# Raw Bass DLRM tower: the batch-tile pipeline from gathered-vector transposes through the pairwise dot products to the first dense layer, reordered around a late group of features

A Trainium2 kernel in raw Bass, reviewed for correctness before it was run.

## The reference

~~~python
import numpy as np
import jax
import jax.numpy as jnp
def _softmax(x, axis=-1):
    return jax.nn.softmax(x, axis=axis)
def _gelu(x):
    return jax.nn.gelu(x, approximate=True)
def _silu(x):
    return jax.nn.silu(x)
def _sigmoid(x):
    return jax.nn.sigmoid(x)
def _layernorm(x, axis=-1, eps=1e-05):
    m = jnp.mean(x, axis=axis, keepdims=True)
    v = jnp.var(x, axis=axis, keepdims=True)
    return (x - m) / jnp.sqrt(v + eps)
def _scatter_add(tgt, idx, src, axis=0):
    return tgt.at[idx].add(src)
def _segment_sum(src, seg, n):
    return jax.ops.segment_sum(src, seg, n)
kernel_name = 'mk_dlrm_tower_d1_rec_r8_61515e'
def setup_inputs(seed: int=0):
    np.random.seed(seed)
    _w = jnp.asarray
    def _rec_inputs():
        import jax
        import jax.numpy as jnp
        _tk = jax.random.key(seed)
        ids = jnp.stack([jax.random.randint(jax.random.fold_in(_tk, 200 + f), (512,), 0, v, jnp.int32) for f, v in enumerate([1000, 1250, 125000, 12500, 1250, 1250, 1250, 1250, 1250, 1000, 1250, 12500, 1000, 1250, 12500, 12500, 1000, 1000, 12500, 1000, 12500, 12500, 1000, 12500, 1250, 1000])], axis=1)
        tbl_0 = 0.05 * jax.random.normal(jax.random.fold_in(_tk, 500 + 0), (1000, 128), jnp.float32)
        tbl_1 = 0.05 * jax.random.normal(jax.random.fold_in(_tk, 500 + 1), (1250, 128), jnp.float32)
        tbl_2 = 0.05 * jax.random.normal(jax.random.fold_in(_tk, 500 + 2), (125000, 128), jnp.float32)
        tbl_3 = 0.05 * jax.random.normal(jax.random.fold_in(_tk, 500 + 3), (12500, 128), jnp.float32)
        tbl_4 = 0.05 * jax.random.normal(jax.random.fold_in(_tk, 500 + 4), (1250, 128), jnp.float32)
        tbl_5 = 0.05 * jax.random.normal(jax.random.fold_in(_tk, 500 + 5), (1250, 128), jnp.float32)
        tbl_6 = 0.05 * jax.random.normal(jax.random.fold_in(_tk, 500 + 6), (1250, 128), jnp.float32)
        tbl_7 = 0.05 * jax.random.normal(jax.random.fold_in(_tk, 500 + 7), (1250, 128), jnp.float32)
        tbl_8 = 0.05 * jax.random.normal(jax.random.fold_in(_tk, 500 + 8), (1250, 128), jnp.float32)
        tbl_9 = 0.05 * jax.random.normal(jax.random.fold_in(_tk, 500 + 9), (1000, 128), jnp.float32)
        tbl_10 = 0.05 * jax.random.normal(jax.random.fold_in(_tk, 500 + 10), (1250, 128), jnp.float32)
        tbl_11 = 0.05 * jax.random.normal(jax.random.fold_in(_tk, 500 + 11), (12500, 128), jnp.float32)
        tbl_12 = 0.05 * jax.random.normal(jax.random.fold_in(_tk, 500 + 12), (1000, 128), jnp.float32)
        tbl_13 = 0.05 * jax.random.normal(jax.random.fold_in(_tk, 500 + 13), (1250, 128), jnp.float32)
        tbl_14 = 0.05 * jax.random.normal(jax.random.fold_in(_tk, 500 + 14), (12500, 128), jnp.float32)
        tbl_15 = 0.05 * jax.random.normal(jax.random.fold_in(_tk, 500 + 15), (12500, 128), jnp.float32)
        tbl_16 = 0.05 * jax.random.normal(jax.random.fold_in(_tk, 500 + 16), (1000, 128), jnp.float32)
        tbl_17 = 0.05 * jax.random.normal(jax.random.fold_in(_tk, 500 + 17), (1000, 128), jnp.float32)
        tbl_18 = 0.05 * jax.random.normal(jax.random.fold_in(_tk, 500 + 18), (12500, 128), jnp.float32)
        tbl_19 = 0.05 * jax.random.normal(jax.random.fold_in(_tk, 500 + 19), (1000, 128), jnp.float32)
        tbl_20 = 0.05 * jax.random.normal(jax.random.fold_in(_tk, 500 + 20), (12500, 128), jnp.float32)
        tbl_21 = 0.05 * jax.random.normal(jax.random.fold_in(_tk, 500 + 21), (12500, 128), jnp.float32)
        tbl_22 = 0.05 * jax.random.normal(jax.random.fold_in(_tk, 500 + 22), (1000, 128), jnp.float32)
        tbl_23 = 0.05 * jax.random.normal(jax.random.fold_in(_tk, 500 + 23), (12500, 128), jnp.float32)
        tbl_24 = 0.05 * jax.random.normal(jax.random.fold_in(_tk, 500 + 24), (1250, 128), jnp.float32)
        tbl_25 = 0.05 * jax.random.normal(jax.random.fold_in(_tk, 500 + 25), (1000, 128), jnp.float32)
        _rk = jax.random.fold_in(_tk, 7)
        r_dense_proj = -0.000520686 + 1.00062 * jax.random.normal(jax.random.fold_in(_rk, 101), (512, 128), jnp.float32)
        W_top1 = 0.0405887 * jax.random.normal(jax.random.fold_in(_tk, 801), (607, 512), jnp.float32)
        W_top2 = 0.0441942 * jax.random.normal(jax.random.fold_in(_tk, 802), (512, 256), jnp.float32)
        W_top3 = 0.0625 * jax.random.normal(jax.random.fold_in(_tk, 803), (256, 1), jnp.float32)
        b_top1 = jnp.zeros((512,), jnp.float32)
        b_top2 = jnp.zeros((256,), jnp.float32)
        return (r_dense_proj, ids, tbl_0, tbl_1, tbl_2, tbl_3, tbl_4, tbl_5, tbl_6, tbl_7, tbl_8, tbl_9, tbl_10, tbl_11, tbl_12, tbl_13, tbl_14, tbl_15, tbl_16, tbl_17, tbl_18, tbl_19, tbl_20, tbl_21, tbl_22, tbl_23, tbl_24, tbl_25, W_top1, b_top1, W_top2, b_top2, W_top3)
    r_dense_proj, ids, tbl_0, tbl_1, tbl_2, tbl_3, tbl_4, tbl_5, tbl_6, tbl_7, tbl_8, tbl_9, tbl_10, tbl_11, tbl_12, tbl_13, tbl_14, tbl_15, tbl_16, tbl_17, tbl_18, tbl_19, tbl_20, tbl_21, tbl_22, tbl_23, tbl_24, tbl_25, W_top1, b_top1, W_top2, b_top2, W_top3 = _rec_inputs()
    def _L0_rec_setup():
        import jax, jax.numpy as jnp
        import numpy as np
        key = jax.random.key(seed)
        k1, k2 = jax.random.split(key)
        B, N_SPARSE, D = (2048, 26, 128)
        dense_proj = jax.random.normal(k1, (B, D), dtype=jnp.float32)
        sparse_embs = jax.random.normal(k2, (B, N_SPARSE, D), dtype=jnp.float32)
        return {'dense_proj': dense_proj, 'sparse_embs': sparse_embs}
    _L0_rec_all = _L0_rec_setup()
    _L0_rec_in = {k: v for k, v in _L0_rec_all.items() if k in ()}
    del _L0_rec_all
    return {'r_dense_proj': r_dense_proj, 'ids': ids, 'tbl_0': tbl_0, 'tbl_1': tbl_1, 'tbl_2': tbl_2, 'tbl_3': tbl_3, 'tbl_4': tbl_4, 'tbl_5': tbl_5, 'tbl_6': tbl_6, 'tbl_7': tbl_7, 'tbl_8': tbl_8, 'tbl_9': tbl_9, 'tbl_10': tbl_10, 'tbl_11': tbl_11, 'tbl_12': tbl_12, 'tbl_13': tbl_13, 'tbl_14': tbl_14, 'tbl_15': tbl_15, 'tbl_16': tbl_16, 'tbl_17': tbl_17, 'tbl_18': tbl_18, 'tbl_19': tbl_19, 'tbl_20': tbl_20, 'tbl_21': tbl_21, 'tbl_22': tbl_22, 'tbl_23': tbl_23, 'tbl_24': tbl_24, 'tbl_25': tbl_25, 'W_top1': W_top1, 'b_top1': b_top1, 'W_top2': W_top2, 'b_top2': b_top2, 'W_top3': W_top3}
def reference(r_dense_proj, ids, tbl_0, tbl_1, tbl_2, tbl_3, tbl_4, tbl_5, tbl_6, tbl_7, tbl_8, tbl_9, tbl_10, tbl_11, tbl_12, tbl_13, tbl_14, tbl_15, tbl_16, tbl_17, tbl_18, tbl_19, tbl_20, tbl_21, tbl_22, tbl_23, tbl_24, tbl_25, W_top1, b_top1, W_top2, b_top2, W_top3):
    import jax
    import jax.numpy as jnp
    def _L0_rec_ref(dense_proj, sparse_embs):
        import jax, jax.numpy as jnp
        import numpy as np
        all_vecs = jnp.concatenate([dense_proj[:, None, :], sparse_embs], axis=1)
        n = all_vecs.shape[1]
        interactions = jnp.einsum('bnd,bmd->bnm', all_vecs, all_vecs)
        rows, cols = np.triu_indices(n, k=1)
        interact_flat = interactions[:, rows, cols]
        return jnp.concatenate([dense_proj, interact_flat], axis=1)
    e = jnp.stack([tbl_0[ids[:, 0]], tbl_1[ids[:, 1]], tbl_2[ids[:, 2]], tbl_3[ids[:, 3]], tbl_4[ids[:, 4]], tbl_5[ids[:, 5]], tbl_6[ids[:, 6]], tbl_7[ids[:, 7]], tbl_8[ids[:, 8]], tbl_9[ids[:, 9]], tbl_10[ids[:, 10]], tbl_11[ids[:, 11]], tbl_12[ids[:, 12]], tbl_13[ids[:, 13]], tbl_14[ids[:, 14]], tbl_15[ids[:, 15]], tbl_16[ids[:, 16]], tbl_17[ids[:, 17]], tbl_18[ids[:, 18]], tbl_19[ids[:, 19]], tbl_20[ids[:, 20]], tbl_21[ids[:, 21]], tbl_22[ids[:, 22]], tbl_23[ids[:, 23]], tbl_24[ids[:, 24]], tbl_25[ids[:, 25]]], axis=1)
    z = _L0_rec_ref(r_dense_proj, e)
    z = z.reshape(z.shape[0], -1)
    h = jnp.concatenate([z, r_dense_proj], axis=1)
    h = jnp.maximum(h @ W_top1 + b_top1, 0.0)
    h = jnp.maximum(h @ W_top2 + b_top2, 0.0)
    y = h @ W_top3
    return y
_drawn_inputs = setup_inputs
def setup_inputs(seed=0):
    import zlib
    import numpy as np
    out = dict(_drawn_inputs(seed))
    spreads = {'b_top1': (0.0, 0.1), 'b_top2': (0.0, 0.1)}
    factors = {}
    for name, (base, spread) in spreads.items():
        noise = np.random.default_rng([zlib.crc32(name.encode()), seed]).standard_normal(out[name].shape)
        drawn = base * np.exp(spread * noise) if base else spread * noise
        out[name] = jnp.asarray(drawn.astype(out[name].dtype))
    for name, factor in factors.items():
        out[name] = (out[name] * factor).astype(out[name].dtype)
    return out
~~~

## The kernel before

This version passed the check below.

~~~python
import concourse.bass as bass
from concourse import mybir
from contextlib import ExitStack
def dlrm_tower(nc, dense, ids, ids_t, tables, w1, b1, w2, b2, w3, y_out):
    fp32 = mybir.dt.float32
    bf16 = mybir.dt.bfloat16
    int32 = mybir.dt.int32
    ALU = mybir.AluOpType
    ACT = mybir.ActivationFunctionType
    P = 128
    B, D = dense.shape
    F = len(tables)
    NV = F + 1
    H1, H2 = w2.shape
    TILES = B // P
    OC1, OC2 = H1 // P, H2 // P
    PAIRS = NV * (NV - 1) // 2
    HOT = [17, 20, 23, 26]
    HOT_STEP = HOT[1] - HOT[0]
    ROWS = tables[HOT[0] - 1].shape[0]
    PC = 8
    RP = ROWS // PC
    assert all(tables[v - 1].shape[0] == ROWS for v in HOT) and RP * PC == ROWS and RP <= P and ROWS < 2 ** 15
    ORDER = [v for v in range(F, -1, -1) if v not in HOT]
    UNITS = [ORDER[i:i + 4] for i in range(0, len(ORDER), 4)]
    NU = len(UNITS)
    HEAD_UNITS = 4
    PAIR_UNITS = 2
    HEAD_AFTER = [[0], [1, 2], [3]] + [[] for _ in HOT[3:]]
    assert NU % PAIR_UNITS == 0
    def pair_columns(i):
        vs = [v for k in range(PAIR_UNITS * i, PAIR_UNITS * (i + 1)) for v in UNITS[k] if v > 0]
        return slice(min(vs) - 1, max(vs))
    SLOTS = 32
    QUAD = P // SLOTS
    CH = -(-NV // QUAD)
    SPAN = 128
    RQ = 1024 // SPAN
    FILLS = P // QUAD // RQ
    FILLED = FILLS // 2
    DVE_SAMPLES, ACT_SAMPLES = (0, 1), (2, 3)
    def pair_row(n, m):
        return D + n * NV - n * (n + 1) // 2 + m - n - 1
    ids_v = ids.rearrange("(t p) f -> t p f", p=P)
    dense_v = dense.rearrange("(t p) d -> t p d", p=P)
    ctx = ExitStack()
    with ctx:
        def sb(name, shape, dt=fp32):
            return ctx.enter_context(nc.sbuf_tensor(name, shape, dt))
        def pb(name, shape):
            return ctx.enter_context(nc.psum_tensor(name, shape, fp32))
        def sem(name):
            return ctx.enter_context(nc.semaphore(name))
        ident = sb("ident", [P, P])
        idx = sb("idx", [P, F], int32)
        vecs = sb("vecs", [P, NV, D])
        xT = sb("xT", [P, P, SLOTS])
        denseT = sb("denseT", [P, P])
        gram = sb("gram", [P, CH, P])
        w1p = sb("w1p", [P, CH, H1])
        w1d = sb("w1d", [P, 2, H1])
        w2s = sb("w2s", [P, OC1, H2])
        w3s = sb("w3s", [P, OC2])
        b1s = sb("b1s", [P, OC1])
        b2s = sb("b2s", [P, OC2])
        h1 = sb("h1", [P, OC1, P])
        h2 = sb("h2", [P, OC2, P])
        y_row = sb("y_row", [1, B])
        hot_ids = sb("hot_ids", [P, len(HOT), B], int32)
        hot_ids16 = sb("hot_ids16", [P, len(HOT), B], mybir.dt.int16)
        hot_table = sb("hot_table", [RP, len(HOT), PC, D])
        row_int = sb("row_int", [P, PC], int32)
        row_no = sb("row_no", [P, PC])
        hot_part = sb("hot_part", [RP, len(HOT), 3, PC, D], bf16)
        hot_left = sb("hot_left", [RP, 2, PC, D])
        one_hot = sb("one_hot", [RP, len(HOT), PC, B], bf16)
        zero = sb("zero", [P, 1])
        hotT = sb("hotT", [P, B, len(HOT)])
        ps_t = [pb(f"ps_t{i}", [P, 4, P]) for i in range(2)]
        ps_g = [pb(f"ps_g{i}", [P, RQ, SPAN]) for i in range(2)]
        ps_m = [pb(f"ps_m{i}", [P, 4, P]) for i in range(2)]
        ps_h1 = [ps_m[o // 2][:, o % 2, :] for o in range(OC1)]
        ps_h2 = [ps_g[o][:, 0, :] for o in range(OC2)]
        ps_y = ps_m[0][0:1, 2, :]
        ps_hot = [ps_g[j // 2][:, j % 2 * 4:j % 2 * 4 + 4, :].rearrange("p a b -> p (a b)") for j in range(len(HOT))]
        w1p_zeroed = sem("w1p_zeroed")
        xT_zeroed = sem("xT_zeroed")
        ident_zero = sem("ident_zero")
        ident_ready = sem("ident_ready")
        rows_counted = sem("rows_counted")
        row_no_ready = sem("row_no_ready")
        hot_ids16_ready = sem("hot_ids16_ready")
        idx_in = [sem(f"idx_in{i}") for i in range(NU // PAIR_UNITS)]
        dense_in = sem("dense_in")
        gathers_begun = sem("gathers_begun")
        gathered = [sem(f"gathered{k}") for k in range(NU)]
        hot_ids_in = [sem(f"hot_ids_in{j}") for j in range(len(HOT))]
        hot_table_in = [sem(f"hot_table_in{j}") for j in range(len(HOT))]
        part_hi = sem("part_hi")
        part_left = sem("part_left")
        part_mid = sem("part_mid")
        part_lo = sem("part_lo")
        zero_ready = sem("zero_ready")
        one_hot_ready = sem("one_hot_ready")
        hot_sums = sem("hot_sums")
        hot_moved = sem("hot_moved")
        hot_placed = sem("hot_placed")
        w1d_in = sem("w1d_in")
        w1d_added = sem("w1d_added")
        denseT_ready = sem("denseT_ready")
        w1p_in = sem("w1p_in")
        w2_in = sem("w2_in")
        bias_in = sem("bias_in")
        transposed = sem("transposed")
        xT_dve = sem("xT_dve")
        xT_act = sem("xT_act")
        dots = [sem(f"dots{r}") for r in range(2)]
        gram_dve = [sem(f"gram_dve{r}") for r in range(2)]
        gram_act = [sem(f"gram_act{r}") for r in range(2)]
        h1_sums = [sem(f"h1_sums{i}") for i in range(2)]
        h1_dve = sem("h1_dve")
        h1_act = sem("h1_act")
        h2_sums = [sem(f"h2_sums{o}") for o in range(2)]
        h2_dve = sem("h2_dve")
        h2_act = sem("h2_act")
        y_sums = sem("y_sums")
        y_copied = sem("y_copied")
        y_stored = sem("y_stored")
        def evacuate_unit(copy, k):
            vs = UNITS[k]
            a = 0
            while a < len(vs):
                e = a + 1
                while e < len(vs) and vs[e] == vs[e - 1] - 1:
                    e += 1
                lo = len(vs) - e
                src = ps_t[k % 2][:, lo:lo + e - a, :].rearrange("p v b -> p b v")
                last = copy(xT[:, :, vs[e - 1]:vs[a] + 1], src)
                a = e
            return last
        def evacuate_gram(copy, i, samples):
            for s in samples:
                own = ps_g[i % 2][SLOTS * s:SLOTS * (s + 1), :, 0:QUAD * QUAD * CH]
                own = own.rearrange("p q (s c g) -> p s g c q", s=QUAD, g=QUAD)[:, s]
                for g in range(QUAD):
                    dst = gram[SLOTS * g:SLOTS * (g + 1), :, i * RQ * QUAD:(i + 1) * RQ * QUAD]
                    dst = dst.rearrange("p c (q s) -> p s c q", s=QUAD)[:, s]
                    last = copy(dst, own[:, g])
            return last
        def wait(eng, signal, value):
            if not isinstance(value, int) or value > 0:
                eng.wait_ge(signal, value)
        block = ctx.enter_context(nc.Block())
        @block.sync
        def _(sp):
            def load_idx(t, i):
                cols = pair_columns(i)
                sp.dma_start(idx[:, cols], ids_v[t][:, cols]).then_inc(idx_in[i], 16)
            def load_dense(t):
                sp.dma_start(vecs[:, 0, :], dense_v[t]).then_inc(dense_in, 16)
            load_idx(0, 0)
            for j, v in enumerate(HOT):
                sp.dma_start(hot_ids[:, j, :], ids_t[v - 1:v, :].to_broadcast([P, B])).then_inc(hot_ids_in[j], 16)
                sp.dma_start(hot_table[:, j, :, :], tables[v - 1].rearrange("(p c) d -> p c d", c=PC)
                             ).then_inc(hot_table_in[j], 16)
                if j == 0:
                    for i in range(1, NU // PAIR_UNITS):
                        load_idx(0, i)
            load_dense(0)
            sp.dma_start(w1d[:, 0, :], w1[0:D, :]).then_inc(w1d_in, 16)
            sp.dma_start(w1d[:, 1, :], w1[D + PAIRS:D + PAIRS + D, :]).then_inc(w1d_in, 16)
            with nc.allow_non_contiguous_dma(reason="biases and the last layer, once, under 2 KB each"):
                sp.dma_start(b1s[:, :], b1.rearrange("(c p) -> p c", p=P)).then_inc(bias_in, 16)
                sp.dma_start(b2s[:, :], b2.rearrange("(c p) -> p c", p=P)).then_inc(bias_in, 16)
                sp.dma_start(w2s[:, :, :], w2.rearrange("(c p) n -> p c n", p=P)).then_inc(w2_in, 16)
                sp.dma_start(w3s[:, :], w3.rearrange("(c p) o -> p (c o)", p=P)).then_inc(w2_in, 16)
            sp.wait_ge(w1p_zeroed, 1)
            for n in range(F):
                p0 = SLOTS * (n % QUAD) + n + 1
                sp.dma_start(w1p[p0:p0 + F - n, n // QUAD, :],
                             w1[pair_row(n, n + 1):pair_row(n, F) + 1, :]).then_inc(w1p_in, 16)
            for t in range(1, TILES):
                for i in range(NU // PAIR_UNITS):
                    sp.wait_ge(transposed, NU * (t - 1) + PAIR_UNITS * (i + 1))
                    load_idx(t, i)
                load_dense(t)
            sp.wait_ge(y_copied, TILES)
            sp.dma_start(y_out.rearrange("b o -> o b"), y_row[:, :]).then_inc(y_stored, 16)
            sp.wait_ge(y_stored, 16)
        @block.gpsimd
        def _(pool):
            nc.gpsimd.memset(ident[:], 0.0).then_inc(ident_zero, 1)
            nc.gpsimd.iota(row_int[:], pattern=[[1, PC]], base=0, channel_multiplier=PC).then_inc(rows_counted, 1)
            pool.wait_ge(ident_zero, 1)
            nc.gpsimd.affine_select(out=ident[:], in_=ident[:], compare_op=ALU.not_equal, fill=1.0, base=0,
                                    pattern=[[-1, P]], channel_multiplier=1).then_inc(ident_ready, 1)
            def gather_tile(t):
                for k in range(NU):
                    if k % PAIR_UNITS == 0:
                        pool.wait_ge(idx_in[k // PAIR_UNITS], 16 * (t + 1))
                        pool.sem_inc(gathers_begun, 1)
                    for v in UNITS[k]:
                        if v > 0:
                            nc.gpsimd.indirect_dma_start(
                                vecs[:, v, :], None, tables[v - 1],
                                bass.IndirectOffsetOnAxis(ap=idx[:, v - 1:v].bitcast(mybir.dt.uint32), axis=0),
                            ).then_inc(gathered[k], 16)
            gather_tile(0)
            with pool.Fori(1, TILES) as t:
                gather_tile(t)
        @block.tensor
        def _(pe):
            xT_moved = [xT_dve, xT_act]
            def look_up(j):
                pe.wait_ge(one_hot_ready, j + 1)
                for i, part_ready in enumerate((part_hi, part_mid, part_lo)):
                    pe.wait_ge(part_ready, j + 1)
                    for c in range(PC):
                        last = nc.tensor.matmul(ps_hot[j], hot_part[:, j, i, c, :], one_hot[:, j, c, :],
                                                start=(i == 0 and c == 0), stop=(i == 2 and c == PC - 1))
                last.then_inc(hot_sums, 1)
            def transpose_unit(t, k):
                pe.wait_ge(gathered[k], 16 * len([v for v in UNITS[k] if v > 0]) * (t + 1))
                if 0 in UNITS[k]:
                    pe.wait_ge(dense_in, 16 * (t + 1))
                wait(pe, xT_moved[k % 2], (NU // 2) * t + k // 2)
                for i, v in enumerate(reversed(UNITS[k])):
                    last = nc.tensor.matmul(ps_t[k % 2][:, i, :], vecs[:, v, :], ident[:], start=True, stop=True,
                                            is_transpose=True)
                last.then_inc(transposed, 1)
            def dot_products(t):
                pe.wait_ge(xT_dve, (NU // 2) * (t + 1))
                pe.wait_ge(xT_act, (NU // 2) * (t + 1))
                pe.wait_ge(hot_placed, t + 1)
                for i in range(FILLS):
                    wait(pe, gram_dve[i % 2], FILLED * t + i // 2)
                    wait(pe, gram_act[i % 2], FILLED * t + i // 2)
                    for q in range(RQ):
                        b = (i * RQ + q) * QUAD
                        m = xT[:, b:b + QUAD, :].rearrange("p b s -> p (b s)")
                        n = xT[:, b:b + QUAD, 0:CH * QUAD]
                        last = nc.tensor.matmul(ps_g[i % 2][:, q, 0:QUAD * QUAD * CH], m, n, start=True, stop=True)
                    last.then_inc(dots[i % 2], 1)
            def h1_add(w, x, start=False, stop=False):
                for o in range(OC1):
                    last = nc.tensor.matmul(ps_h1[o], w[:, o * P:(o + 1) * P], x, start=start and o % 2 == 0,
                                            stop=stop and o % 2 == 1, skip_group_check=True)
                    if stop and o % 2 == 1:
                        last.then_inc(h1_sums[o // 2], 1)
            def layer1(t):
                pe.wait_ge(w1d_added, 1)
                wait(pe, y_copied, t)
                pe.wait_ge(denseT_ready, t + 1)
                h1_add(w1d[:, 0, :], denseT[:], start=True)
                pe.wait_ge(w1p_in, 16 * F)
                for r in range(2):
                    pe.wait_ge(gram_dve[r], FILLED * (t + 1))
                    pe.wait_ge(gram_act[r], FILLED * (t + 1))
                for c in range(CH):
                    h1_add(w1p[:, c, :], gram[:, c, :], stop=(c == CH - 1))
            def layer2(t):
                pe.wait_ge(w2_in, 32)
                for c in range(OC1):
                    pe.wait_ge(h1_dve if c < 2 else h1_act, 2 * t + c % 2 + 1)
                    if c < 3:
                        for o in range(OC2):
                            nc.tensor.matmul(ps_h2[o], w2s[:, c, o * P:(o + 1) * P], h1[:, c, :],
                                             start=(c == 0), stop=False)
                    else:
                        for o in range(OC2):
                            nc.tensor.matmul(ps_h2[o], w2s[:, c, o * P:(o + 1) * P], h1[:, c, :], start=False,
                                             stop=True).then_inc(h2_sums[o], 1)
            def layer3(t):
                for c in range(OC2):
                    pe.wait_ge(h2_dve if c == 0 else h2_act, t + 1)
                    last = nc.tensor.matmul(ps_y, w3s[:, c:c + 1], h2[:, c, :], start=(c == 0), stop=(c == OC2 - 1))
                last.then_inc(y_sums, 1)
            def tile(t, then_next):
                for k in range(HEAD_UNITS, NU):
                    transpose_unit(t, k)
                dot_products(t)
                if then_next:
                    transpose_unit(t + 1, 0)
                    transpose_unit(t + 1, 1)
                layer1(t)
                if then_next:
                    transpose_unit(t + 1, 2)
                layer2(t)
                if then_next:
                    transpose_unit(t + 1, 3)
                layer3(t)
            pe.wait_ge(ident_ready, 1)
            for j in range(len(HOT)):
                look_up(j)
                for k in HEAD_AFTER[j]:
                    transpose_unit(0, k)
            tile(0, True)
            with pe.Fori(1, TILES - 1) as t:
                tile(t, True)
            tile(TILES - 1, False)
        @block.vector
        def _(dve):
            copy = nc.vector.tensor_copy
            def build_one_hot(j):
                dve.wait_ge(hot_ids_in[j], 16)
                copy(hot_ids16[:, j, :], hot_ids[:, j, :]).then_inc(hot_ids16_ready, 1)
                dve.wait_ge(hot_ids16_ready, j + 1)
                for c in range(PC):
                    last = nc.vector.tensor_scalar(one_hot[:, j, c, :], hot_ids16[0:RP, j, :], row_no[0:RP, c:c + 1],
                                                   None, ALU.is_equal)
                last.then_inc(one_hot_ready, 1)
            def take_hi(j):
                dve.wait_ge(part_hi, j + 1)
                nc.vector.tensor_tensor(hot_left[:, j % 2], hot_table[:, j], hot_part[:, j, 0],
                                        ALU.subtract).then_inc(part_left, 1)
            def take_mid(j):
                dve.wait_ge(part_mid, j + 1)
                nc.vector.tensor_tensor(hot_part[:, j, 2], hot_left[:, j % 2], hot_part[:, j, 1],
                                        ALU.subtract).then_inc(part_lo, 1)
            def move_units(t, first, end):
                for k in range(first, end):
                    if k % 2 == 0:
                        dve.wait_ge(transposed, NU * t + k + 1)
                        evacuate_unit(copy, k).then_inc(xT_dve, 1)
            def move_gram(t):
                for i in range(FILLS):
                    dve.wait_ge(dots[i % 2], FILLED * t + i // 2 + 1)
                    evacuate_gram(copy, i, DVE_SAMPLES).then_inc(gram_dve[i % 2], 1)
            def tile(t, then_next):
                move_units(t, HEAD_UNITS, NU)
                move_gram(t)
                if then_next:
                    move_units(t + 1, 0, 2)
                dve.wait_ge(h1_sums[0], t + 1)
                for o in range(2):
                    nc.vector.tensor_scalar(h1[:, o, :], ps_h1[o], b1s[:, o:o + 1], 0.0, ALU.add,
                                            ALU.max).then_inc(h1_dve, 1)
                if then_next:
                    move_units(t + 1, 2, 3)
                dve.wait_ge(h2_sums[0], t + 1)
                nc.vector.tensor_scalar(h2[:, 0, :], ps_h2[0], b2s[:, 0:1], 0.0, ALU.add, ALU.max).then_inc(h2_dve, 1)
                if then_next:
                    move_units(t + 1, 3, HEAD_UNITS)
                dve.wait_ge(y_sums, t + 1)
                copy(y_row[:, bass.ts(t, P)], ps_y).then_inc(y_copied, 1)
            nc.vector.memset(zero[:], 0.0).then_inc(zero_ready, 1)
            nc.vector.memset(xT[:, :, NV:SLOTS], 0.0).then_inc(xT_zeroed, 1)
            dve.wait_ge(rows_counted, 1)
            copy(row_no[:], row_int[:]).then_inc(row_no_ready, 1)
            dve.wait_ge(row_no_ready, 1)
            build_one_hot(0)
            take_hi(0)
            for j in range(len(HOT)):
                if j + 1 < len(HOT):
                    build_one_hot(j + 1)
                take_mid(j)
                if j + 1 < len(HOT):
                    take_hi(j + 1)
                if j > 0:
                    for k in HEAD_AFTER[j - 1]:
                        move_units(0, k, k + 1)
            dve.wait_ge(w1d_in, 32)
            nc.vector.tensor_tensor(w1d[:, 0, :], w1d[:, 0, :], w1d[:, 1, :], ALU.add).then_inc(w1d_added, 1)
            dve.wait_ge(bias_in, 32)
            tile(0, True)
            with dve.Fori(1, TILES - 1) as t:
                tile(t, True)
            tile(TILES - 1, False)
        @block.scalar
        def _(act):
            copy = nc.scalar.copy
            def place_hot(t):
                copy(xT[:, :, HOT[0]:HOT[-1] + 1:HOT_STEP], hotT[:, bass.ts(t, P), :]).then_inc(hot_placed, 1)
            def move_units(t, first, end):
                for k in range(first, end):
                    if k % 2 == 1:
                        act.wait_ge(transposed, NU * t + k + 1)
                        evacuate_unit(copy, k).then_inc(xT_act, 1)
                        if k == NU - 1:
                            copy(denseT[:], ps_t[k % 2][:, 0, :]).then_inc(denseT_ready, 1)
            def move_gram(t):
                for i in range(FILLS):
                    act.wait_ge(dots[i % 2], FILLED * t + i // 2 + 1)
                    evacuate_gram(copy, i, ACT_SAMPLES).then_inc(gram_act[i % 2], 1)
            def tile(t, then_next):
                move_units(t, HEAD_UNITS, NU)
                move_gram(t)
                if then_next:
                    move_units(t + 1, 0, 2)
                act.wait_ge(h1_sums[1], t + 1)
                for o in range(2, OC1):
                    nc.scalar.activation(h1[:, o, :], ps_h1[o], ACT.Relu, bias=b1s[:, o:o + 1]).then_inc(h1_act, 1)
                if then_next:
                    move_units(t + 1, 2, 3)
                act.wait_ge(h2_sums[1], t + 1)
                nc.scalar.activation(h2[:, 1, :], ps_h2[1], ACT.Relu, bias=b2s[:, 1:2]).then_inc(h2_act, 1)
                if then_next:
                    move_units(t + 1, 3, HEAD_UNITS)
                    place_hot(t + 1)
            def round_hi(j):
                act.wait_ge(hot_table_in[j], 16)
                copy(hot_part[:, j, 0], hot_table[:, j]).then_inc(part_hi, 1)
            def round_mid(j):
                act.wait_ge(part_left, j + 1)
                copy(hot_part[:, j, 1], hot_left[:, j % 2]).then_inc(part_mid, 1)
            act.wait_ge(zero_ready, 1)
            copy(w1p[:], zero[:].unsqueeze(2).to_broadcast([P, CH, H1])).then_inc(w1p_zeroed, 1)
            round_hi(0)
            round_mid(0)
            round_hi(1)
            act.wait_ge(xT_zeroed, 1)
            for j in range(len(HOT)):
                if j + 1 < len(HOT):
                    round_mid(j + 1)
                if j + 2 < len(HOT):
                    round_hi(j + 2)
                act.wait_ge(hot_sums, j + 1)
                copy(hotT[:, :, j], ps_hot[j]).then_inc(hot_moved, 1)
                for k in HEAD_AFTER[j]:
                    move_units(0, k, k + 1)
            act.wait_ge(hot_moved, len(HOT))
            place_hot(0)
            act.wait_ge(bias_in, 32)
            tile(0, True)
            with act.Fori(1, TILES - 1) as t:
                tile(t, True)
            tile(TILES - 1, False)
def kernel(**inputs):
    import numpy as np
    import concourse.bacc as bacc
    from concourse.bass_utils import run_bass_kernel_spmd
    nc = bacc.Bacc("TRN2", target_bir_lowering=False, num_devices=1)
    fields = inputs["ids"].shape[1]
    names = ["r_dense_proj", "ids"] + [f"tbl_{i}" for i in range(fields)]
    names += ["W_top1", "b_top1", "W_top2", "b_top2", "W_top3"]
    arrays, aps = {}, {}
    for name in names:
        a = np.ascontiguousarray(inputs[name])
        arrays[f"in_{name}"] = a
        aps[name] = nc.dram_tensor(f"in_{name}", a.shape, mybir.dt.from_np(a.dtype), kind="ExternalInput").ap()
    arrays["in_ids_t"] = np.ascontiguousarray(np.asarray(inputs["ids"]).T)
    ids_t = nc.dram_tensor("in_ids_t", arrays["in_ids_t"].shape, mybir.dt.from_np(arrays["in_ids_t"].dtype),
                           kind="ExternalInput").ap()
    batch = inputs["ids"].shape[0]
    y = nc.dram_tensor("y", (batch, 1), mybir.dt.float32, kind="ExternalOutput").ap()
    dlrm_tower(nc, aps["r_dense_proj"], aps["ids"], ids_t, [aps[f"tbl_{i}"] for i in range(fields)],
               aps["W_top1"], aps["b_top1"], aps["W_top2"], aps["b_top2"], aps["W_top3"], y)
    result = run_bass_kernel_spmd(nc, [arrays], core_ids=[0])
    return result.results[0]["y"]
~~~

## The change

The change takes features 1 to 3 out of the critical path. They become a last unit, `LATE`, which is gathered and transposed while the pair products for the other features already run. Each fill of `ps_g` now computes only chunks 1 to 6 of the Gram matrix. Chunk 0, the only chunk whose weights involve features 1 to 3, is computed afterwards into one bank of `ps_g[0]`. The dense part of layer 1 moves ahead of the dot products, so the tensor engine has work while the last gathers land.

~~~diff
--- before.py
+++ after.py
@@ -20,11 +20,14 @@
     ROWS = tables[HOT[0] - 1].shape[0]
     PC = 8
     RP = ROWS // PC
     assert all(tables[v - 1].shape[0] == ROWS for v in HOT) and RP * PC == ROWS and RP <= P and ROWS < 2 ** 15
-    ORDER = [v for v in range(F, -1, -1) if v not in HOT]
-    UNITS = [ORDER[i:i + 4] for i in range(0, len(ORDER), 4)]
+    LATE = [3, 2, 1]
+    EARLY = [v for v in range(F, 0, -1) if v not in HOT + LATE] + [0]
+    UNITS = [EARLY[i:i + 4] for i in range(0, len(EARLY), 4)] + [LATE]
     NU = len(UNITS)
+    DENSE_UNIT = NU - 2
+    assert DENSE_UNIT % 2 == 0 and 0 in UNITS[DENSE_UNIT]
     HEAD_UNITS = 4
     PAIR_UNITS = 2
     HEAD_AFTER = [[0], [1, 2], [3]] + [[] for _ in HOT[3:]]
     assert NU % PAIR_UNITS == 0
@@ -33,12 +36,14 @@
         return slice(min(vs) - 1, max(vs))
     SLOTS = 32
     QUAD = P // SLOTS
     CH = -(-NV // QUAD)
+    assert max(LATE) < QUAD
     SPAN = 128
     RQ = 1024 // SPAN
     FILLS = P // QUAD // RQ
-    FILLED = FILLS // 2
+    FILLED = [FILLS // 2 + 1, FILLS // 2]
+    HALF = P // 2
     DVE_SAMPLES, ACT_SAMPLES = (0, 1), (2, 3)
     def pair_row(n, m):
         return D + n * NV - n * (n + 1) // 2 + m - n - 1
     ids_v = ids.rearrange("(t p) f -> t p f", p=P)
@@ -81,8 +86,9 @@
         ps_m = [pb(f"ps_m{i}", [P, 4, P]) for i in range(2)]
         ps_h1 = [ps_m[o // 2][:, o % 2, :] for o in range(OC1)]
         ps_h2 = [ps_g[o][:, 0, :] for o in range(OC2)]
         ps_y = ps_m[0][0:1, 2, :]
+        ps_chunk0 = ps_g[0][:, 0:4, :].rearrange("p a (b n) -> p (a b) n", n=QUAD * QUAD)
         ps_hot = [ps_g[j // 2][:, j % 2 * 4:j % 2 * 4 + 4, :].rearrange("p a b -> p (a b)") for j in range(len(HOT))]
         w1p_zeroed = sem("w1p_zeroed")
         xT_zeroed = sem("xT_zeroed")
         ident_zero = sem("ident_zero")
@@ -113,8 +119,9 @@
         bias_in = sem("bias_in")
         transposed = sem("transposed")
         xT_dve = sem("xT_dve")
         xT_act = sem("xT_act")
+        xT_late = sem("xT_late")
         dots = [sem(f"dots{r}") for r in range(2)]
         gram_dve = [sem(f"gram_dve{r}") for r in range(2)]
         gram_act = [sem(f"gram_act{r}") for r in range(2)]
         h1_sums = [sem(f"h1_sums{i}") for i in range(2)]
@@ -125,29 +132,33 @@
         h2_act = sem("h2_act")
         y_sums = sem("y_sums")
         y_copied = sem("y_copied")
         y_stored = sem("y_stored")
-        def evacuate_unit(copy, k):
-            vs = UNITS[k]
+        def evacuate_unit(copy, k, samples=slice(0, P)):
+            vs = sorted(UNITS[k])
             a = 0
             while a < len(vs):
                 e = a + 1
-                while e < len(vs) and vs[e] == vs[e - 1] - 1:
+                while e < len(vs) and vs[e] == vs[e - 1] + 1:
                     e += 1
-                lo = len(vs) - e
-                src = ps_t[k % 2][:, lo:lo + e - a, :].rearrange("p v b -> p b v")
-                last = copy(xT[:, :, vs[e - 1]:vs[a] + 1], src)
+                src = ps_t[k % 2][:, a:e, samples].rearrange("p v b -> p b v")
+                last = copy(xT[:, samples, vs[a]:vs[e - 1] + 1], src)
                 a = e
             return last
-        def evacuate_gram(copy, i, samples):
+        def evacuate_gram(copy, products, chunks, first, samples):
+            quads = products.shape[1]
             for s in samples:
-                own = ps_g[i % 2][SLOTS * s:SLOTS * (s + 1), :, 0:QUAD * QUAD * CH]
-                own = own.rearrange("p q (s c g) -> p s g c q", s=QUAD, g=QUAD)[:, s]
+                own = products[SLOTS * s:SLOTS * (s + 1)].rearrange("p q (s c g) -> p s g c q", s=QUAD, g=QUAD)[:, s]
                 for g in range(QUAD):
-                    dst = gram[SLOTS * g:SLOTS * (g + 1), :, i * RQ * QUAD:(i + 1) * RQ * QUAD]
+                    dst = gram[SLOTS * g:SLOTS * (g + 1), chunks, first:first + QUAD * quads]
                     dst = dst.rearrange("p c (q s) -> p s c q", s=QUAD)[:, s]
                     last = copy(dst, own[:, g])
             return last
+        def evacuate_fill(copy, i, samples):
+            return evacuate_gram(copy, ps_g[i % 2][:, :, 0:QUAD * QUAD * (CH - 1)], slice(1, CH), i * RQ * QUAD,
+                                 samples)
+        def evacuate_chunk0(copy, samples):
+            return evacuate_gram(copy, ps_chunk0, slice(0, 1), 0, samples)
         def wait(eng, signal, value):
             if not isinstance(value, int) or value > 0:
                 eng.wait_ge(signal, value)
         block = ctx.enter_context(nc.Block())
@@ -209,9 +220,8 @@
             with pool.Fori(1, TILES) as t:
                 gather_tile(t)
         @block.tensor
         def _(pe):
-            xT_moved = [xT_dve, xT_act]
             def look_up(j):
                 pe.wait_ge(one_hot_ready, j + 1)
                 for i, part_ready in enumerate((part_hi, part_mid, part_lo)):
                     pe.wait_ge(part_ready, j + 1)
@@ -222,43 +232,64 @@
             def transpose_unit(t, k):
                 pe.wait_ge(gathered[k], 16 * len([v for v in UNITS[k] if v > 0]) * (t + 1))
                 if 0 in UNITS[k]:
                     pe.wait_ge(dense_in, 16 * (t + 1))
-                wait(pe, xT_moved[k % 2], (NU // 2) * t + k // 2)
-                for i, v in enumerate(reversed(UNITS[k])):
+                if k % 2 == 0:
+                    wait(pe, xT_dve, 3 * t + k // 2)
+                elif k == 1:
+                    wait(pe, xT_late, 2 * t)
+                else:
+                    wait(pe, xT_act, 2 * t + k // 2)
+                for i, v in enumerate(sorted(UNITS[k])):
                     last = nc.tensor.matmul(ps_t[k % 2][:, i, :], vecs[:, v, :], ident[:], start=True, stop=True,
                                             is_transpose=True)
                 last.then_inc(transposed, 1)
+            def region_free(t, r, filled):
+                wait(pe, gram_dve[r], FILLED[r] * t + filled)
+                wait(pe, gram_act[r], FILLED[r] * t + filled)
+            def quad_dots(out, q, ns):
+                of_quad = xT[:, q * QUAD:(q + 1) * QUAD, :]
+                return nc.tensor.matmul(out, of_quad.rearrange("p b s -> p (b s)"), of_quad[:, :, ns],
+                                        start=True, stop=True)
             def dot_products(t):
-                pe.wait_ge(xT_dve, (NU // 2) * (t + 1))
-                pe.wait_ge(xT_act, (NU // 2) * (t + 1))
+                pe.wait_ge(xT_dve, 3 * (t + 1))
+                pe.wait_ge(xT_act, 2 * (t + 1))
                 pe.wait_ge(hot_placed, t + 1)
                 for i in range(FILLS):
-                    wait(pe, gram_dve[i % 2], FILLED * t + i // 2)
-                    wait(pe, gram_act[i % 2], FILLED * t + i // 2)
+                    region_free(t, i % 2, i // 2)
                     for q in range(RQ):
-                        b = (i * RQ + q) * QUAD
-                        m = xT[:, b:b + QUAD, :].rearrange("p b s -> p (b s)")
-                        n = xT[:, b:b + QUAD, 0:CH * QUAD]
-                        last = nc.tensor.matmul(ps_g[i % 2][:, q, 0:QUAD * QUAD * CH], m, n, start=True, stop=True)
+                        last = quad_dots(ps_g[i % 2][:, q, 0:QUAD * QUAD * (CH - 1)], i * RQ + q,
+                                         slice(QUAD, QUAD * CH))
                     last.then_inc(dots[i % 2], 1)
+                    if i == FILLS // 2 - 1:
+                        transpose_unit(t, NU - 1)
+                region_free(t, 0, FILLED[0] - 1)
+                for half in range(2):
+                    pe.wait_ge(xT_late, 2 * t + half + 1)
+                    for q in range(half * HALF // QUAD, (half + 1) * HALF // QUAD):
+                        last = quad_dots(ps_chunk0[:, q, :], q, slice(0, QUAD))
+                last.then_inc(dots[0], 1)
             def h1_add(w, x, start=False, stop=False):
                 for o in range(OC1):
                     last = nc.tensor.matmul(ps_h1[o], w[:, o * P:(o + 1) * P], x, start=start and o % 2 == 0,
                                             stop=stop and o % 2 == 1, skip_group_check=True)
                     if stop and o % 2 == 1:
                         last.then_inc(h1_sums[o // 2], 1)
-            def layer1(t):
+            def layer1_dense(t):
                 pe.wait_ge(w1d_added, 1)
                 wait(pe, y_copied, t)
                 pe.wait_ge(denseT_ready, t + 1)
                 h1_add(w1d[:, 0, :], denseT[:], start=True)
+            def layer1_pairs(t):
                 pe.wait_ge(w1p_in, 16 * F)
                 for r in range(2):
-                    pe.wait_ge(gram_dve[r], FILLED * (t + 1))
-                    pe.wait_ge(gram_act[r], FILLED * (t + 1))
-                for c in range(CH):
-                    h1_add(w1p[:, c, :], gram[:, c, :], stop=(c == CH - 1))
+                    pe.wait_ge(gram_dve[r], FILLED[r] * t + FILLS // 2)
+                    pe.wait_ge(gram_act[r], FILLED[r] * t + FILLS // 2)
+                for c in range(1, CH):
+                    h1_add(w1p[:, c, :], gram[:, c, :])
+                pe.wait_ge(gram_dve[0], FILLED[0] * (t + 1))
+                pe.wait_ge(gram_act[0], FILLED[0] * (t + 1))
+                h1_add(w1p[:, 0, :], gram[:, 0, :], stop=True)
             def layer2(t):
                 pe.wait_ge(w2_in, 32)
                 for c in range(OC1):
                     pe.wait_ge(h1_dve if c < 2 else h1_act, 2 * t + c % 2 + 1)
@@ -275,15 +306,16 @@
                     pe.wait_ge(h2_dve if c == 0 else h2_act, t + 1)
                     last = nc.tensor.matmul(ps_y, w3s[:, c:c + 1], h2[:, c, :], start=(c == 0), stop=(c == OC2 - 1))
                 last.then_inc(y_sums, 1)
             def tile(t, then_next):
-                for k in range(HEAD_UNITS, NU):
+                for k in range(HEAD_UNITS, NU - 1):
                     transpose_unit(t, k)
+                layer1_dense(t)
                 dot_products(t)
                 if then_next:
                     transpose_unit(t + 1, 0)
                     transpose_unit(t + 1, 1)
-                layer1(t)
+                layer1_pairs(t)
                 if then_next:
                     transpose_unit(t + 1, 2)
                 layer2(t)
                 if then_next:
@@ -320,15 +352,19 @@
             def move_units(t, first, end):
                 for k in range(first, end):
                     if k % 2 == 0:
                         dve.wait_ge(transposed, NU * t + k + 1)
+                        if k == DENSE_UNIT:
+                            copy(denseT[:], ps_t[k % 2][:, 0, :]).then_inc(denseT_ready, 1)
                         evacuate_unit(copy, k).then_inc(xT_dve, 1)
             def move_gram(t):
                 for i in range(FILLS):
-                    dve.wait_ge(dots[i % 2], FILLED * t + i // 2 + 1)
-                    evacuate_gram(copy, i, DVE_SAMPLES).then_inc(gram_dve[i % 2], 1)
+                    dve.wait_ge(dots[i % 2], FILLED[i % 2] * t + i // 2 + 1)
+                    evacuate_fill(copy, i, DVE_SAMPLES).then_inc(gram_dve[i % 2], 1)
+                dve.wait_ge(dots[0], FILLED[0] * (t + 1))
+                evacuate_chunk0(copy, DVE_SAMPLES).then_inc(gram_dve[0], 1)
             def tile(t, then_next):
-                move_units(t, HEAD_UNITS, NU)
+                move_units(t, HEAD_UNITS, NU - 1)
                 move_gram(t)
                 if then_next:
                     move_units(t + 1, 0, 2)
                 dve.wait_ge(h1_sums[0], t + 1)
@@ -375,16 +411,21 @@
                 for k in range(first, end):
                     if k % 2 == 1:
                         act.wait_ge(transposed, NU * t + k + 1)
                         evacuate_unit(copy, k).then_inc(xT_act, 1)
-                        if k == NU - 1:
-                            copy(denseT[:], ps_t[k % 2][:, 0, :]).then_inc(denseT_ready, 1)
             def move_gram(t):
                 for i in range(FILLS):
-                    act.wait_ge(dots[i % 2], FILLED * t + i // 2 + 1)
-                    evacuate_gram(copy, i, ACT_SAMPLES).then_inc(gram_act[i % 2], 1)
+                    act.wait_ge(dots[i % 2], FILLED[i % 2] * t + i // 2 + 1)
+                    if i == FILLS - 1:
+                        evacuate_unit(copy, NU - 1, slice(HALF, P)).then_inc(xT_late, 1)
+                    evacuate_fill(copy, i, ACT_SAMPLES).then_inc(gram_act[i % 2], 1)
+                    if i == FILLS // 2 - 1:
+                        act.wait_ge(transposed, NU * (t + 1))
+                        evacuate_unit(copy, NU - 1, slice(0, HALF)).then_inc(xT_late, 1)
+                act.wait_ge(dots[0], FILLED[0] * (t + 1))
+                evacuate_chunk0(copy, ACT_SAMPLES).then_inc(gram_act[0], 1)
             def tile(t, then_next):
-                move_units(t, HEAD_UNITS, NU)
+                move_units(t, HEAD_UNITS, NU - 1)
                 move_gram(t)
                 if then_next:
                     move_units(t + 1, 0, 2)
                 act.wait_ge(h1_sums[1], t + 1)
~~~

## The check

The check is the build for the chip, then a run in the instruction-level simulator with its race detector on. The run must end, and the outputs must be finite and agree with the reference within bounds. The ways it can end:

A. it passes
B. a data race: two accesses to the same memory (SBUF, PSUM or DRAM) that nothing orders, a PSUM bank conflict among them
C. a semaphore race: a wait that different increments can meet, or an increment or clear that is not ordered with a wait and can change what the wait sees
D. deadlock or hang: instructions wait on each other for ever, whether the build finds the cycle, the simulator stops, or the run times out
E. NaN or inf turns up in an output or on the way
F. wrong values: finite, but they differ from the reference by more than the check allows
G. a read of memory that was never written or still holds another tile's data, or an access out of bounds
H. the build refuses the kernel: no space, an operand or instruction that the hardware rules do not allow, or a check of the builder such as low-precision accumulation
I. the chip stops the program with an error

## The review, before the run

**Units and layout.**
- `UNITS` is [25,24,22,21], [19,18,16,15], [14..11], [10..7], [6,5,4,0], [3,2,1], so `NU` = 6 and `DENSE_UNIT` = 4.
- `pair_columns` gives 14:25, 6:14 and 0:6. All are contiguous and cover every gathered id.
- Transposes and `evacuate_unit` both use sorted order, and feature 0 sits at position 0 of `ps_t[0]`, as the `denseT` copy expects. Safe.
- Fill products are 4·24 = 96 columns, split as s=4, c=6, g=4. Chunk 0 is 32 quads of 16 columns, exactly one 2 KiB bank. Source and destination shapes agree ([32,6,8] and [32,1,32]).

**Semaphore counts per tile.**
- `transposed` counts 6, and unit 5 makes it `NU * (t + 1)`. `xT_dve` counts 3 (units 0, 2, 4), `xT_act` 2 (units 1, 3) and `xT_late` 2.
- Before unit 1 overwrites `ps_t[1]`, the tensor engine waits for `xT_late` at 2t. Unit 3 waits for `xT_act` at 2t+1 and unit 5 at 2t+2. Each covers the previous reader.
- `dots[0]`, `gram_dve[0]` and `gram_act[0]` count 3; index 1 counts 2. `region_free` asks 3t, 2t, 3t+1, 2t+1, then 3t+2 before chunk 0. All match.
- Each new semaphore wait has one incrementing engine, so no wait can be met by the wrong increment.

**Reuse in flight.**
- `denseT` for t+1 is written after unit 4 of t+1 is transposed, which follows `layer1_dense(t)` in tensor order. The `denseT` copy precedes the `xT_dve` increment that frees `ps_t[0]`.
- The first half of the late columns is written after `dots` for fills 0 and 1. Fills 2 and 3 read only samples 64 to 127. The second half waits for `dots[1]` of fill 3. No race.
- `ps_m` is started again only after `y_copied` reaches t. The PSUM page says that a start clears bits over the bank and the quadrants written. No other group starts in these banks between `layer1_dense` and the end of `layer1_pairs`.
- `ps_h2` reuses `ps_g` only after every Gram evacuation has been waited for. DVE and ACT read different quadrants.

**Deadlock.** Fills 2 and 3 themselves wait only for the evacuations of fills 0 and 1. Chunk 0 needs the ACT steps that follow `dots` of fill 3. Unit 5 needs unit 3, already evacuated. There is no cycle.

**Uninitialised reads: the place to trust least.** `quad_dots` narrows only the moving operand (`of_quad[:, :, ns]`). The stationary operand is `of_quad.rearrange("p b s -> p (b s)")`, all 32 slots, including slots 1 to 3.

In tile 0, the writers of `xT` before the fills are units 0 to 4, `place_hot(0)` and `nc.vector.memset(xT[:, :, NV:SLOTS], 0.0)`. These cover slots 0, 4 to 26 and 27 to 31. Slots 1, 2 and 3 have no writer yet:
- Fills 0 and 1 run before unit 5 is even transposed.
- Fills 2 and 3 read samples 64 to 127, whose late columns ACT writes only after fill 3.

So all four fills of tile 0 read unwritten SBUF, which the simulator holds as NaN. Each stationary column becomes an output partition, so partitions 32·s+1 to 32·s+3 of every product are NaN. `evacuate_fill` copies them to `gram[32*g+1 .. 32*g+3, 1:7, :]`.

The weights there are zero. For n ≥ 4 the first weight row is `SLOTS * (n % QUAD) + n + 1`, so m is at least 5. But `h1_add(w1p[:, c, :], gram[:, c, :])` contracts over all 128 partitions, and 0·NaN is NaN. Every h1 output of tile 0 is contaminated.

From tile 1 on, the slots hold finite values of the tile before, and the zero weights cancel them. Only the first pass is exposed. The old version wrote every used slot before any product, and the pad slots were zeroed for this reason. The memset was not widened to slots 1 to 3.

The fault could be named at the unwritten read itself or as the NaN it produces. A simulator that fills with NaN favours the latter.

Chances: A 5%, B 3%, C 1%, D 2%, E 58%, F 2%, G 27%, H 2%, I 0%.

Forecast: E.

## The result

The version read memory that it had not written, or went out of bounds.

~~~text
RuntimeError: Attempt to read data for sbuf tensor xT (id: 9) accessed memory that's partially uninitialized
~~~

## The repair

A later version passed the same check. Against the failing version:

~~~diff
--- before.py
+++ after.py
@@ -381,6 +381,7 @@
                 copy(y_row[:, bass.ts(t, P)], ps_y).then_inc(y_copied, 1)
             nc.vector.memset(zero[:], 0.0).then_inc(zero_ready, 1)
             nc.vector.memset(xT[:, :, NV:SLOTS], 0.0).then_inc(xT_zeroed, 1)
+            nc.vector.memset(xT[:, :, 0:QUAD], 0.0).then_inc(xT_zeroed, 1)
             dve.wait_ge(rows_counted, 1)
             copy(row_no[:], row_int[:]).then_inc(row_no_ready, 1)
             dve.wait_ge(row_no_ready, 1)
@@ -449,7 +450,7 @@
             round_hi(0)
             round_mid(0)
             round_hi(1)
-            act.wait_ge(xT_zeroed, 1)
+            act.wait_ge(xT_zeroed, 2)
             for j in range(len(HOT)):
                 if j + 1 < len(HOT):
                     round_mid(j + 1)
~~~

## Which parts matter

Each of these was run through the same check:

- only the part of the repair at lines 384 to 384 (from `dve.wait_ge(rows_counted, 1)`) of the failing version: passed the check
- only the part of the repair at lines 452 to 452 (from `act.wait_ge(xT_zeroed, 1)`) of the failing version: deadlocked ("DeadlockException: Deadlock detected! / simulate(): machine quiescent with 52 timeline(s) still parked — deadlock: /   core 0 I-1000: parked on DeviceAcquire { device: Engine { engine: DVE, component: WAIT_STAGE }, role: OTHER, parts: DeviceParts { mask: 65535, mode: 0 } }")

## Why

**The fault.** `quad_dots` narrows only the moving operand. It takes `of_quad[:, :, ns]` for that one, but `of_quad.rearrange("p b s -> p (b s)")`, all 32 slots of four samples, for the stationary one. In the old version every feature slot was written before the first product, so a 32-slot read was fully written. The change moves features 1, 2 and 3 into `LATE = [3, 2, 1]` and starts the products before that unit is in `xT`.

**The order of events in `tile(0, True)`.** `dot_products(0)` first waits for `xT_dve` at 3, `xT_act` at 2 and `hot_placed` at 1. By then these slots have been written:
- 4 to 16, 18, 19, 21, 22, 24 and 25, and slot 0, by the evacuations of units 0 to 4;
- 17, 20, 23 and 26, by `place_hot(0)`;
- 27 to 31, by `nc.vector.memset(xT[:, :, NV:SLOTS], 0.0)`.

Slots 1, 2 and 3 have no writer at that point. Unit 5 is transposed only under `if i == FILLS // 2 - 1`, after fills 0 and 1. Its first half reaches `xT` after that, and its second half only after fill 3.

`quad_dots` is the only reader of `xT`. The first product, with i = 0 and q = 0, therefore reads 29 written slots and 3 unwritten ones per sample. That fits "accessed memory that's partially uninitialized" on `xT`. The moving slice, slots 4 to 27, is fully written.

**What repairs it.** The added `nc.vector.memset(xT[:, :, 0:QUAD], 0.0)` passed the check by itself, so it is the repair. It writes slots 0 to 3 before any product.

It gives right values as well as a written read. The unneeded products land on partitions 32g+1 to 32g+3 of Gram chunks 1 to 6. There n is at least 4 and m at most 3, so the `w1p` rows are the zeroed ones. Zero or stale finite values times zero weights add nothing. From the second tile on, the slots hold the previous tile's finite values.

**The other line.** `act.wait_ge(xT_zeroed, 2)` alone deadlocked. In the vector block, one memset increments `xT_zeroed`, once, near the start. In the scalar block, the wait stands after `round_hi(1)` and before the loop over `HOT`. ACT waits for 2 from a semaphore that stops at 1.

The rest follows from the code. In DVE's loop at j = 1, `take_mid(1)` waits for `part_mid` at 2. Its increment is in ACT's `round_mid(1)`, which stands after ACT's stuck wait, so DVE waits for ACT. This agrees with a timeline parked on acquiring the DVE wait stage, though the message does not say which instruction I-1000 is.

With the memset present, the value 2 makes ACT wait for both memsets. The run with the memset alone shows that the check does not need it.

**Not settled.** The message names neither the instruction nor the slots. That the spread of NaN would have failed the output check, had the read been allowed, was not run. Nor was narrowing the stationary operand, which would change the output's partition layout.

## On a chip

The code suggests harm only by chance: on the first tile, products of leftover SBUF bytes would be multiplied by the zero rows of `w1p`, which is harmless if every such product is finite and can ruin the outputs of the samples concerned if one is NaN or infinite. This rests on the code's arithmetic; no skill page states what unwritten SBUF holds on a chip, and nothing was run there.

## The review in hindsight

The review named the cause and chose the other letter, E instead of G. It found the step that matters: "`quad_dots` narrows only the moving operand", with "Slots 1, 2 and 3 have no writer yet". It listed every writer of `xT` before the fills, and the repair zeroes the three slots it found without one, and slot 0 with them.

The step that went wrong is "A simulator that fills with NaN favours the latter." It held it likelier, without support, that the unwritten read would be allowed and only its consequence reported.

The order in the code spoke against that. The read in `quad_dots` is the first event. A NaN must still pass through the product in `ps_g`, the copy by `evacuate_fill` into `gram` and then `h1_add` before it can reach an output. The earliest event, an unwritten read in its own right, deserved the larger chance over its 27%.

The counts of semaphores, the bank reuse and the zero-weight argument agree with the repaired version, which passed with those parts unchanged.

## What to carry to other kernels

When a change delays the writing of part of a buffer, list for every reader which elements each operand touches, the stationary and the moving one separately, and check that each has a writer ordered before the first read of it. Zero weights make the result independent of an unneeded finite operand, but they do not make an unwritten read acceptable to the check. When a semaphore's wait is raised, check that enough increments can arrive without passing that wait: the wait for 2 with one increment deadlocked.
